# Reordered first loads, respaced projection and MLP pieces in the attention steps, and a relocated down-projection for one expert tile around the conditional

A Trainium2 kernel in Tile, reviewed for correctness before it was run.

## The reference

~~~python
import numpy as np
import jax
import jax.numpy as jnp
def _softmax(x, axis=-1):
    return jax.nn.softmax(x, axis=axis)
def _gelu(x):
    return jax.nn.gelu(x, approximate=True)
def _silu(x):
    return jax.nn.silu(x)
def _sigmoid(x):
    return jax.nn.sigmoid(x)
def _layernorm(x, axis=-1, eps=1e-05):
    m = jnp.mean(x, axis=axis, keepdims=True)
    v = jnp.var(x, axis=axis, keepdims=True)
    return (x - m) / jnp.sqrt(v + eps)
def _scatter_add(tgt, idx, src, axis=0):
    return tgt.at[idx].add(src)
def _segment_sum(src, seg, n):
    return jax.ops.segment_sum(src, seg, n)
kernel_name = 'mk_flamingo_gated_d1_seqx_r4_56dd21'
def setup_inputs(seed: int=0):
    np.random.seed(seed)
    _w = jnp.asarray
    def _rec_inputs():
        import jax
        import jax.numpy as jnp
        _rk = jax.random.key(seed)
        x = -0.0003929 + 0.9999 * jax.random.normal(jax.random.fold_in(_rk, 1), (4, 512, 256), jnp.float32)
        _lenS = 512 - jax.random.randint(jax.random.fold_in(_rk, 7), (4,), 0, max(1, 512 // 4) + 1, jnp.int32)
        _lenS2 = 1601 - jax.random.randint(jax.random.fold_in(_rk, 8), (4,), 0, max(1, 1601 // 4) + 1, jnp.int32)
        _ctx_768P = jax.random.normal(jax.random.fold_in(_rk, 11), (4, 16, 192), jnp.float32)
        _ctx_768c = jax.random.dirichlet(jax.random.fold_in(_rk, 511), 0.3 * jnp.ones((16,), jnp.float32), (4, 1601))
        _ctx_768t = jnp.einsum('bsk,bkd->bsd', _ctx_768c, _ctx_768P)
        _ctx_768t = _ctx_768t * jax.lax.rsqrt(jnp.mean(jnp.square(_ctx_768t)) + 1e-12) * 0.953939
        ctx_768 = -0.00055796 + 0.999787 * (_ctx_768t + 0.3 * jax.random.normal(jax.random.fold_in(_rk, 611), (4, 1601, 192), jnp.float32))
        _g = jax.random.normal(jax.random.fold_in(_rk, 9001), (2, 1), jnp.float32)
        _g = jnp.sign(_g) * jnp.maximum(jnp.abs(_g), 1.0) + (_g == 0) * 1.0
        g_xattn = _g[0]
        g_ffn = _g[1]
        return (x, ctx_768, g_xattn, g_ffn)
    x, ctx_768, g_xattn, g_ffn = _rec_inputs()
    def _L0_xattn_setup():
        import jax, jax.numpy as jnp
        import numpy as np
        IMAGE_DIM = 256
        TEXT_DIM = 192
        NUM_HEADS = 16
        HEAD_DIM = IMAGE_DIM // NUM_HEADS
        key = jax.random.key(seed)
        ks = jax.random.split(key, 14)
        B, N, M = (4, 1024, 128)
        s_img = 1.0 / np.sqrt(IMAGE_DIM)
        s_txt = 1.0 / np.sqrt(TEXT_DIM)
        s_ff = 1.0 / np.sqrt(2 * IMAGE_DIM)
        return {'x': jax.random.normal(ks[0], (B, N, IMAGE_DIM), jnp.float32), 'y': jax.random.normal(ks[1], (B, M, TEXT_DIM), jnp.float32), 'Wq': jax.random.normal(ks[2], (IMAGE_DIM, IMAGE_DIM), jnp.float32) * s_img, 'bq': jax.random.normal(ks[3], (IMAGE_DIM,), jnp.float32) * s_img, 'Wk': jax.random.normal(ks[4], (TEXT_DIM, IMAGE_DIM), jnp.float32) * s_txt, 'bk': jax.random.normal(ks[5], (IMAGE_DIM,), jnp.float32) * s_txt, 'Wv': jax.random.normal(ks[6], (TEXT_DIM, IMAGE_DIM), jnp.float32) * s_txt, 'bv': jax.random.normal(ks[7], (IMAGE_DIM,), jnp.float32) * s_txt, 'W1': jax.random.normal(ks[8], (IMAGE_DIM, 2 * IMAGE_DIM), jnp.float32) * s_img, 'b1': jax.random.normal(ks[9], (2 * IMAGE_DIM,), jnp.float32) * s_img, 'W2': jax.random.normal(ks[10], (2 * IMAGE_DIM, IMAGE_DIM), jnp.float32) * s_ff, 'b2': jax.random.normal(ks[11], (IMAGE_DIM,), jnp.float32) * s_ff}
    _L0_xattn_all = _L0_xattn_setup()
    _L0_xattn_in = {k: v for k, v in _L0_xattn_all.items() if k in ('Wq', 'bq', 'Wk', 'bk', 'Wv', 'bv', 'W1', 'b1', 'W2', 'b2')}
    del _L0_xattn_all
    def _L0_ffn_setup():
        import jax, jax.numpy as jnp
        import numpy as np
        B, S, H, I, E_ROUTED, TOP_K = (8, 512, 256, 512, 8, 2)
        def _expert(x, Wg, Wu, Wd):
            return jax.nn.silu(x @ Wg.T) * (x @ Wu.T) @ Wd.T
        key = jax.random.key(seed)
        ks = jax.random.split(key, 9)
        s = 0.02
        return {'x': jax.random.normal(ks[0], (B, S, H), dtype=jnp.float32), 'Wg_s': jax.random.normal(ks[1], (I, H), dtype=jnp.float32) * s, 'Wu_s': jax.random.normal(ks[2], (I, H), dtype=jnp.float32) * s, 'Wd_s': jax.random.normal(ks[3], (H, I), dtype=jnp.float32) * s, 'Wg': jax.random.normal(ks[4], (E_ROUTED, I, H), dtype=jnp.float32) * s, 'Wu': jax.random.normal(ks[5], (E_ROUTED, I, H), dtype=jnp.float32) * s, 'Wd': jax.random.normal(ks[6], (E_ROUTED, H, I), dtype=jnp.float32) * s, 'Wr': jax.random.normal(ks[7], (E_ROUTED, H), dtype=jnp.float32) * s, 'rb': jnp.zeros((E_ROUTED,), dtype=jnp.float32)}
    _L0_ffn_all = _L0_ffn_setup()
    _L0_ffn_in = {k: v for k, v in _L0_ffn_all.items() if k in ('Wg_s', 'Wu_s', 'Wd_s', 'Wg', 'Wu', 'Wd', 'Wr', 'rb')}
    del _L0_ffn_all
    return {'x': x, 'ctx_768': ctx_768, 'g_xattn': g_xattn, 'g_ffn': g_ffn, 'L0_xattn_Wq': _L0_xattn_in['Wq'], 'L0_xattn_bq': _L0_xattn_in['bq'], 'L0_xattn_Wk': _L0_xattn_in['Wk'], 'L0_xattn_bk': _L0_xattn_in['bk'], 'L0_xattn_Wv': _L0_xattn_in['Wv'], 'L0_xattn_bv': _L0_xattn_in['bv'], 'L0_xattn_W1': _L0_xattn_in['W1'], 'L0_xattn_b1': _L0_xattn_in['b1'], 'L0_xattn_W2': _L0_xattn_in['W2'], 'L0_xattn_b2': _L0_xattn_in['b2'], 'L0_ffn_Wg_s': _L0_ffn_in['Wg_s'], 'L0_ffn_Wu_s': _L0_ffn_in['Wu_s'], 'L0_ffn_Wd_s': _L0_ffn_in['Wd_s'], 'L0_ffn_Wg': _L0_ffn_in['Wg'], 'L0_ffn_Wu': _L0_ffn_in['Wu'], 'L0_ffn_Wd': _L0_ffn_in['Wd'], 'L0_ffn_Wr': _L0_ffn_in['Wr'], 'L0_ffn_rb': _L0_ffn_in['rb']}
def reference(x, ctx_768, g_xattn, g_ffn, L0_xattn_Wq, L0_xattn_bq, L0_xattn_Wk, L0_xattn_bk, L0_xattn_Wv, L0_xattn_bv, L0_xattn_W1, L0_xattn_b1, L0_xattn_W2, L0_xattn_b2, L0_ffn_Wg_s, L0_ffn_Wu_s, L0_ffn_Wd_s, L0_ffn_Wg, L0_ffn_Wu, L0_ffn_Wd, L0_ffn_Wr, L0_ffn_rb):
    import jax
    import jax.numpy as jnp
    def _L0_xattn_ref(x, y, Wq, bq, Wk, bk, Wv, bv, W1, b1, W2, b2):
        import jax, jax.numpy as jnp
        import numpy as np
        IMAGE_DIM = 256
        TEXT_DIM = 192
        NUM_HEADS = 16
        HEAD_DIM = IMAGE_DIM // NUM_HEADS
        B, N, _ = x.shape
        M = y.shape[1]
        q = (x @ Wq + bq).reshape(B, N, NUM_HEADS, HEAD_DIM)
        k = (y @ Wk + bk).reshape(B, M, NUM_HEADS, HEAD_DIM)
        v = (y @ Wv + bv).reshape(B, M, NUM_HEADS, HEAD_DIM)
        scale = 1.0 / np.sqrt(HEAD_DIM)
        scores = jnp.einsum('bnhd,bmhd->bhnm', q, k) * scale
        attn = jax.nn.softmax(scores, axis=-1)
        out = jnp.einsum('bhnm,bmhd->bnhd', attn, v).reshape(B, N, IMAGE_DIM)
        h = jax.nn.relu(out @ W1 + b1)
        return h @ W2 + b2
    def _L0_ffn_ref(x, Wg_s, Wu_s, Wd_s, Wg, Wu, Wd, Wr, rb):
        import jax, jax.numpy as jnp
        import numpy as np
        B, S, H, I, E_ROUTED, TOP_K = (8, 512, 256, 512, 8, 2)
        def _expert(x, Wg, Wu, Wd):
            return jax.nn.silu(x @ Wg.T) * (x @ Wu.T) @ Wd.T
        shared = _expert(x, Wg_s, Wu_s, Wd_s)
        logits = jnp.einsum('bsh,eh->bse', x, Wr) + rb
        probs = jax.nn.sigmoid(logits)
        scores, idx = jax.lax.top_k(probs, TOP_K)
        cw = (jax.nn.one_hot(idx, E_ROUTED, dtype=x.dtype) * scores[..., None]).sum(-2)
        out = shared
        for e in range(E_ROUTED):
            out = out + cw[..., e:e + 1] * _expert(x, Wg[e], Wu[e], Wd[e])
        return out
    x = x + jnp.tanh(g_xattn[0]) * _L0_xattn_ref(_layernorm(x, axis=-1), ctx_768, L0_xattn_Wq, L0_xattn_bq, L0_xattn_Wk, L0_xattn_bk, L0_xattn_Wv, L0_xattn_bv, L0_xattn_W1, L0_xattn_b1, L0_xattn_W2, L0_xattn_b2)
    x = x + jnp.tanh(g_ffn[0]) * _L0_ffn_ref(_layernorm(x, axis=-1), L0_ffn_Wg_s, L0_ffn_Wu_s, L0_ffn_Wd_s, L0_ffn_Wg, L0_ffn_Wu, L0_ffn_Wd, L0_ffn_Wr, L0_ffn_rb)
    return x
_drawn_inputs = setup_inputs
def setup_inputs(seed=0):
    import zlib
    import numpy as np
    out = dict(_drawn_inputs(seed))
    spreads = {'L0_ffn_rb': (0.0, 0.8)}
    factors = {'L0_xattn_bq': 8.0,
     'L0_xattn_bk': 64.0,
     'L0_ffn_Wg': 3.174,
     'L0_ffn_Wu': 3.135,
     'L0_ffn_Wd': 3.135,
     'L0_ffn_Wr': 3.669,
     'L0_ffn_Wg_s': 3.177,
     'L0_ffn_Wu_s': 2.908,
     'L0_ffn_Wd_s': 2.914}
    for name, (base, spread) in spreads.items():
        noise = np.random.default_rng([zlib.crc32(name.encode()), seed]).standard_normal(out[name].shape)
        drawn = base * np.exp(spread * noise) if base else spread * noise
        out[name] = jnp.asarray(drawn.astype(out[name].dtype))
    for name, factor in factors.items():
        out[name] = (out[name] * factor).astype(out[name].dtype)
    return out
~~~

## The kernel before

This version passed the check below.

Parts that the change does not touch are left out, as marked.

~~~python
from contextlib import ExitStack
import concourse.bass as bass
import concourse.tile as tile
from concourse import mybir
from concourse.masks import make_identity, make_upper_triangular
from concourse._compat import with_exitstack
FP = mybir.dt.float32
AF = mybir.ActivationFunctionType
ALU = mybir.AluOpType
AX = mybir.AxisListType
PSUM = bass.MemoryType.PSUM
P = 128
EPS = 1e-5
HD = 16
HS = 32
HPG = P // HS
TOP = 2
I32 = mybir.dt.int32
U32 = mybir.dt.uint32
BF = mybir.dt.bfloat16
@with_exitstack
def kernel_body(
# ... lines 23 to 25 left out
    ctxT: bass.AP,
    gates: bass.AP,
    wq: bass.AP,
    bq: bass.AP,
    wk: bass.AP,
    bk: bass.AP,
    wv: bass.AP,
    bv: bass.AP,
    w1: bass.AP,
    b1: bass.AP,
# ... lines 36 to 45 left out
):
    nc = tc.nc
    B, D, M = ctxT.shape
    NT, H = x.shape
    S = NT // B
    NTB = S // P
    G = wq.shape[1] // P
    NG = B * G
    NH = G * HPG
    KC = D // 2
    NKT = -(-M // P)
    NCH = 4
    CH = -(-M // NCH)
    chunks = [(c * CH, min(CH, M - c * CH)) for c in range(NCH)]
    NW = M // S
    assert S == NTB * P and NW * S < M and M - NW * S <= P and NTB * NW + 1 == NKT
    ktiles = [(t * P, min(P, M - t * P)) for t in range(NKT)]
    NE = wgT.shape[0]
    NR = NE - 1
    I = wgT.shape[2]
    NI = I // P
    NF = w1.shape[1] // P
    SCALE = 1.0 / HD**0.5
    const = ctx.enter_context(tc.tile_pool(name="const", bufs=1))
    resid = ctx.enter_context(tc.tile_pool(name="resid", bufs=1))
    ident = const.tile([P, P], FP, name="ident")
    make_identity(nc, ident)
    xs = []
    for b in range(B):
        xb = resid.tile([P, NTB, H], FP, name=f"xb{b}")
        xs.append(xb)
    def load_x(b, parts=1):
        n = NTB // parts
        for k in range(parts):
            r = b * S + k * n * P
            nc.sync.dma_start(
                out=xs[b][:, k * n : (k + 1) * n, :],
                in_=x[r : r + n * P, :].rearrange("(t p) h -> p t h", p=P),
            )
    x2T = resid.tile([P, 2, NT], FP, name="x2T")
    TILES = (TOP * NT + NR * (P - 1)) // P
# ... lines 87 to 89 left out
    lgt = resid.tile([P, NT // P, NR], FP, name="lgt")
# ... lines 91 to 101 left out
    gt = const.tile([P, 2], FP, name="gt")
    bq_t = const.tile([P, G], FP, name="bq_t")
    b1_t = const.tile([P, NF], FP, name="b1_t")
    rb_t = const.tile([P, NR], FP, name="rb_t")
    ord_t = const.tile([P, NR], FP, name="ord_t")
    wr_t = const.tile([P, 2, NR], FP, name="wr_t")
    w_sh = resid.tile([P, 6, I], FP, name="w_sh")
    last = ExitStack()
    p2 = last.enter_context(tc.tile_pool(name="p2", bufs=2))
    p1 = last.enter_context(tc.tile_pool(name="p1", bufs=1))
    w1_t = p1.tile([P, 2, NF * P], FP, name="w1_t")
    w2_t = p1.tile([P, NF, H], FP, name="w2_t")
    b2_t = p1.tile([P, H], FP, name="b2_t")
    xattn = ExitStack()
    sp2 = xattn.enter_context(tc.tile_pool(name="sp2", bufs=2, side="right"))
    sp1 = xattn.enter_context(tc.tile_pool(name="sp1", bufs=1, side="right"))
    esp = xattn.enter_context(tc.tile_pool(name="esp", bufs=10, side="right"))
    wq_t = sp1.tile([P, 2, G * P], FP, name="wq_t")
    wq_d = sp1.tile([P, 2, NH * HD], FP, name="wq_d")
    bq_d = sp1.tile([P, 2], FP, name="bq_d")
    bk_d = sp1.tile([P, 2], FP, name="bk_d")
    wk_t = sp1.tile([KC, 2, NH * HD], FP, name="wk_t")
    wv_t = sp1.tile([KC + 1, 2, G * P], FP, name="wv_t")
    ps_ms = ctx.enter_context(tc.tile_pool(name="ps_ms", bufs=1, space=PSUM))
    ps_av = ctx.enter_context(tc.tile_pool(name="ps_av", bufs=1, space=PSUM))
    ps_sc = xattn.enter_context(tc.tile_pool(name="ps_sc", bufs=3, space=PSUM))
    ps_mx = xattn.enter_context(tc.tile_pool(name="ps_mx", bufs=3, space=PSUM))
    ctx_t = sp1.tile([KC + 1, 2, M], FP, name="ctx_t")
    nc.vector.memset(ctx_t[KC : KC + 1, 1, :], 1.0)
    ks = [sp1.tile([P, M], FP, name=f"ks_{n}") for n in range(3)]
    qs = [sp1.tile([P, S], FP, name=f"qs_{n}") for n in range(2)]
    vs = [sp1.tile([P, NH, HS], FP, name=f"vs_{n}") for n in range(NKT + 2)]
    neg = sp1.tile([P, NTB, HPG, HS], FP, name="neg")
    nc.gpsimd.memset(ks[0][:, :S], 1.0)
    nc.gpsimd.memset(ks[0][:, S:], 1.0)
    for t in ks[1:]:
        nc.gpsimd.memset(t, 1.0)
    nc.gpsimd.memset(neg, 0.0)
    for n, t in enumerate(vs):
        engine = nc.gpsimd if n % 2 else nc.vector
        engine.memset(t[:, :, HD:], 1.0)
    def load_ctx(b, parts=((0, M),)):
        for o, n in parts:
            nc.sync.dma_start(
                out=ctx_t[:KC, :, o : o + n],
                in_=ctxT[b].rearrange("(c p) m -> p c m", p=KC)[:, :, o : o + n],
            )
    wk_slots = p1.tile([P, NF, S], FP, tag="hid", name="wk_slots")[:KC, :2, :]
    def without_gaps(dst, src, queue):
        for n in range(2):
            queue.dma_start(
                out=dst[n * HPG * HD : (n + 1) * HPG * HD, :],
                in_=src.rearrange("(j r) (h g) -> g j r h", r=HS, g=2)[n, :, :HD, :],
            )
    def first_loads():
        nc.scalar.dma_start(out=wk_slots, in_=wk.rearrange("(c p) n -> p c n", p=KC))
        load_x(0, 2)
        load_ctx(0, chunks[:2])
        nc.sync.dma_start(out=wq_t, in_=wq.rearrange("(c p) n -> p c n", p=P))
        load_ctx(0, chunks[2:])
        without_gaps(bk_d, bk, nc.scalar)
        nc.scalar.dma_start(out=bq_t, in_=bq)
        nc.scalar.dma_start(out=gt, in_=gates.partition_broadcast(P))
        nc.scalar.dma_start(
            out=wv_t[KC : KC + 1, 1, :], in_=bv.rearrange("(o n) -> o n", o=1)
        )
        nc.sync.dma_start(out=wv_t[:KC], in_=wv.rearrange("(c p) n -> p c n", p=KC))
    def other_loads():
        without_gaps(bq_d, bq, nc.sync)
        for b in range(1, B):
            load_x(b)
        for h in range(NH):
            nc.sync.dma_start(
# ... lines 175 to 178 left out
        nc.sync.dma_start(out=w2_t, in_=w2.rearrange("(c p) n -> p c n", p=P))
        nc.sync.dma_start(out=b2_t, in_=b2.partition_broadcast(P))
        nc.sync.dma_start(out=rb_t, in_=rb.partition_broadcast(P))
        nc.sync.dma_start(out=ord_t, in_=order.partition_broadcast(P))
        nc.sync.dma_start(out=wr_t, in_=wrT.rearrange("(c p) e -> p c e", p=P))
    tg = const.tile([P, 2], FP, name="tg")
    def ln_stats(mv, t, src):
        st = p2.tile([P, 6], FP, tag="bnst")
        nc.vector.bn_stats(st, src)
        nc.vector.bn_aggr(mv[:, t, :], st)
    mv1 = const.tile([P, NT // P, 2], FP, name="mv1")
    rstd1 = const.tile([P, NT // P], FP, name="rstd1")
    mv2 = const.tile([P, NT // P, 2], FP, name="mv2")
    rstd2 = const.tile([P, NT // P], FP, name="rstd2")
# ... lines 193 to 195 left out
    def side():
        if sides:
            sides.append(sides.pop(0))
            pool, tag = sides[0]
            return pool.tile([P, S], FP, tag=tag, name=tag)
        return ps_ms.tile([P, S], FP, tag="ms", name="ms")
    def rows(b):
        return slice(b * NTB, (b + 1) * NTB)
    def stats1(b, t):
        ln_stats(mv1, b * NTB + t, xs[b][:, t, :])
    def rstd_of(b, mv, rstd, engine):
        var = p2.tile([P, NTB], FP, tag="var")
        nc.vector.tensor_scalar(var, mv[:, rows(b), 1], EPS, None, ALU.add)
        first = p2.tile([P, NTB], I32, tag="first")
# ... lines 210 to 213 left out
        for n in range(3):
            sq = p2.tile([P, NTB], FP, tag="sq")
            engine.tensor_tensor(sq, y, y, ALU.mult)
            engine.tensor_tensor(sq, sq, var, ALU.mult)
            to = rstd[:, rows(b)]
            if engine is nc.vector:
                engine.scalar_tensor_tensor(to, sq, 1.5, y, ALU.add, ALU.mult)
            else:
                engine.tensor_scalar(sq, sq, 1.5, None, ALU.add)
                engine.tensor_tensor(to, y, sq, ALU.mult)
            y = to
    xn = {}
    def apply(b, mv, rstd, engine):
        xn[b] = p2.tile([P, NTB, H], FP, tag="xn", name=f"xn_{b}")
# ... lines 228 to 237 left out
    def turned(b, c, dst, ps):
        ps = side() if ps is None else ps
        for t in range(NTB):
            nc.tensor.transpose(
                ps[:, t * P : (t + 1) * P], xn[b][:, t, c * P : (c + 1) * P], ident
            )
        nc.scalar.copy(dst, ps)
    def make_xnT(b, c, ps=None):
        if c == 0:
            xnT[b] = sp1.tile([P, 2, S], FP, tag="xnT", name=f"xnT_{b}")
        turned(b, c, xnT[b][:, c, :], ps)
    def half_of(h):
        return slice(0, S) if h is None else slice(h * S // 2, (h + 1) * S // 2)
    def home_of(i):
        qT[i] = qs[i % 2]
        mxs[i] = sp2.tile([P, NTB, HPG, NCH], FP, tag="mxs", name=f"mxs_{i}")
    def first_q(i, ps=None):
        home_of(i)
        ps = side() if ps is None else ps
        for c in range(2):
            nc.tensor.matmul(
                ps,
                lhsT=wq_t[:, c, i * P : (i + 1) * P],
                rhs=xnT[0][:, c, :],
                start=(c == 0),
                stop=(c == 1),
            )
        nc.scalar.activation(qT[i], ps, AF.Identity, bias=bq_t[:, i : i + 1])
    def make_q(b, h2, h):
        ps = side()
        n = half_of(h)
        for c in range(2):
            nc.tensor.matmul(
                ps[:, n],
                lhsT=wq_d[:, c, h2 * P : (h2 + 1) * P],
                rhs=xnT[b][:, c, n],
                start=(c == 0),
                stop=(c == 1),
            )
        if not h:
            qd[b, h2] = sp1.tile([P, S], FP, tag="qd", name=f"qd_{b}_{h2}")
        nc.scalar.activation(
            qd[b, h2][:, n], ps[:, n], AF.Identity, bias=bq_d[:, h2 : h2 + 1]
        )
    def spread_q(i):
        b, g = divmod(i, G)
        home_of(i)
        for j in range(HPG):
            r = (g % 2 * HPG + j) * HD
            nc.sync.dma_start(
                out=qT[i][j * HS : j * HS + HD, :], in_=qd[b, g // 2][r : r + HD, :]
            )
    def make_k(b, h2, part, ps=None):
        if part == 0:
            kd[b, h2] = sp1.tile([P, M], FP, tag="kd", bufs=2, name=f"kd_{b}_{h2}")
        o, n = chunks[part]
        ps = side() if ps is None else ps
        for c in range(2):
            nc.tensor.matmul(
                ps[:, :n],
                lhsT=wk_t[:, c, h2 * P : (h2 + 1) * P],
                rhs=ctx_t[:KC, c, o : o + n],
                start=(c == 0),
                stop=(c == 1),
            )
        nc.scalar.activation(
            kd[b, h2][:, o : o + n], ps[:, :n], AF.Identity, bias=bk_d[:, h2 : h2 + 1]
        )
    def spread(i, queues=(nc.sync,), part=slice(0, M)):
        b, g = divmod(i, G)
        for j in range(HPG):
            r = (g % 2 * HPG + j) * HD
            queues[j % len(queues)].dma_start(
                out=ks[i % 3][j * HS : j * HS + HD, part], in_=kd[b, g // 2][r : r + HD, part]
            )
    def v_of(b, kt):
        return vs[(b * NKT + kt) % (NKT + 2)]
    def make_v(b, kt):
        o, n = ktiles[kt]
        ps = side()
        heads = wv_t.rearrange("p c (h d) -> p c h d", d=HS)
        for c in range(2):
            r = slice(0, KC + c)
            nc.tensor.matmul(
                ps[:n, : NH * HD],
# ... lines 323 to 326 left out
            )
        nc.scalar.copy(
            v_of(b, kt)[:n, :, :HD],
            ps[:n, : NH * HD].rearrange("p (h d) -> p h d", d=HD),
        )
    def slot_of(j):
        return slice(j * HS, (j + 1) * HS)
    REST = M - NW * S
    def maximum(i, u, j, ps, n=0):
        last = u == NTB * NW
        qb, c = (n, NW) if last else divmod(u, NW)
        nc.tensor.matmul(
            ps[:, n * REST : (n + 1) * REST] if last else ps,
            lhsT=qT[i][slot_of(j), qb * P : (qb + 1) * P],
            rhs=ks[i % 3][slot_of(j), c * S : min(c * S + S, M)],
            start=True,
            stop=True,
        )
    def reduce_max(i, u, j, ps):
        if u < NTB * NW:
            qb, c = divmod(u, NW)
            nc.vector.tensor_reduce(mxs[i][:, qb, j, c : c + 1], ps, AX.X, ALU.max)
        else:
            nc.vector.tensor_reduce(
                mxs[i][:, :, j, NW : NW + 1].rearrange("p t o -> p (t o)"),
# ... lines 352 to 355 left out
    def run(burst):
        made = []
        for first, then, at, j, pool, tag in burst:
            made.append(pool.tile([P, S], FP, tag=tag, name=tag))
            first(*at, j, made[-1])
        for n in range(1, NTB):
            for (first, then, at, j, pool, tag), ps in zip(burst, made):
                if first is maximum and at[1] == NTB * NW:
                    first(*at, j, ps, n)
        return [lambda b=b, ps=ps: b[1](*b[2], b[3], ps) for b, ps in zip(burst, made)]
    def negate(i):
# ... lines 367 to 374 left out
    def turn_neg(i):
        negT[i] = side()
        for t in range(NTB):
            nc.tensor.transpose(
                negT[i][:, t * P : (t + 1) * P],
                neg[:, t].rearrange("p j d -> p (j d)"),
                ident,
            )
    def qA_add(i):
        qA[i] = sp2.tile([P, S], FP, tag="qA", name=f"qA_{i}")
        nc.vector.tensor_tensor(qA[i], qT[i], negT[i], ALU.add)
    def score(i, kt, j, ps):
        o, n = ktiles[kt]
        r = slot_of(j)
# ... lines 389 to 392 left out
    def exponent(i, kt, j, ps):
        n = ktiles[kt][1]
        es[(i * NKT + kt) % 2, j] = esp.tile([P, S], FP, tag="es", name="es")
        nc.scalar.activation(es[(i * NKT + kt) % 2, j][:n], ps[:n], AF.Exp, scale=SCALE)
    av = {}
    def add_values(i, kt, h=None):
        b, g = divmod(i, G)
        if kt == 0:
            av[i] = ps_av.tile([P, S], FP, tag="av", name=f"av_{i}")
# ... lines 402 to 411 left out
        if kt == NKT - 1 and h != 0:
            avs[i] = p2.tile([P, S], FP, tag="avs", name=f"avs_{i}")
            nc.vector.tensor_copy(avs[i], av[i])
    def collect(i):
        b, g = divmod(i, G)
        if g % 2 == 0:
            oR[b] = p1.tile([P, S], FP, tag="oR", name=f"oR_{i}")
            oS[b] = p1.tile([P, S], FP, tag="oS", name=f"oS_{i}")
# ... lines 420 to 424 left out
    LOTS = 8
    def divide(b, h2, t):
        if h2 == t == 0:
            oT[b] = p1.tile([P, 2, S], FP, tag="oT", name=f"oT_{b}")
# ... lines 429 to 431 left out
    def normalize(i):
        b, g = divmod(i, G)
        if g == 2:
            toks[b] = p1.tile([P, NTB, P], FP, tag="oS", name=f"toks_{b}")
# ... lines 436 to 441 left out
        rec = p2.tile([P, NTB, HPG, 1], FP, tag="rec")
# ... lines 443 to 454 left out
    def make_oT(b):
        ps = side()
        for t in range(NTB):
            nc.tensor.transpose(ps[:, t * P : (t + 1) * P], toks[b][:, t, :], ident)
        nc.scalar.copy(oT[b][:, 1, :], ps)
    def mlp_in(b, f, h=None):
        if f == 0 and not h:
            hid[b] = p1.tile([P, NF, S], FP, tag="hid", name=f"hid_{b}")
        ps = side()
        n = half_of(h)
        for c in range(2):
            nc.tensor.matmul(
# ... lines 467 to 473 left out
    def mlp_out(b, t, h=None):
        ps = side()
        n = slice(0, H) if h is None else slice(h * H // 2, (h + 1) * H // 2)
        for f in range(NF):
            nc.tensor.matmul(
                ps[:, n],
                lhsT=hid[b][:, f, t * P : (t + 1) * P],
                rhs=w2_t[:, f, n],
                start=(f == 0),
                stop=(f == NF - 1),
            )
        if not h:
            ys[b, t] = p2.tile([P, H], FP, tag="y", name=f"y_{b}_{t}")
        nc.vector.tensor_tensor(ys[b, t][:, n], ps[:, n], b2_t[:, n], ALU.add)
    def residual(b, t):
        xt = xs[b][:, t, :]
        nc.vector.scalar_tensor_tensor(xt, ys[b, t], tg[:, 0:1], xt, ALU.mult, ALU.add)
        ln_stats(mv2, b * NTB + t, xt)
    def route(b, part):
        if part == 0:
            nc.sync.dma_start(
                out=rows_x[b * S : (b + 1) * S, :].rearrange("(t p) h -> p t h", p=P),
                in_=xn[b],
            )
        if part < 2:
            turned(b, part, x2T[:, part, b * S : (b + 1) * S], None)
            return
        ts = range(NTB // 2 * (part - 2), NTB // 2 * (part - 1))
        ps = side().rearrange("p (t e) -> p t e", t=NTB)[:, : len(ts), :NR]
        for n, t in enumerate(ts):
            tt = b * NTB + t
            for c in range(2):
                nc.tensor.matmul(
                    ps[:, n, :],
                    lhsT=x2T[:, c, tt * P : (tt + 1) * P],
                    rhs=wr_t[:, c, :],
                    start=(c == 0),
# ... lines 511 to 518 left out
    LAST = NG * NKT - 1
    late = {s: [] for s in range(-2, LAST + 1)}
    large = set()
    def put(where, i, kt, work, *args):
        if where is late and work not in (spread, spread_q, collect, divide, load_ctx, load_expert, stats1, rstd_of, apply, residual):
            large.add(i * NKT + kt)
        where[i * NKT + kt].append(lambda: work(*args))
    def put_all(i, kts, pieces):
        for kt, piece in zip(kts, pieces, strict=True):
            put(late, i, kt, *piece)
    for b in range(B):
        i = b * G
        nb = b + 1 if b + 1 < B else None
        for g in range(G):
            if i + g:
                put(late, i + g, *((1, normalize) if i + g == NG - 1 else (0, collect)), i + g - 1)
        if b:
            put_all(i, range(NCH), [(make_k, b, 1, part) for part in range(NCH)])
            put(late, i, NCH - 1, spread, i + 2)
            put_all(i, range(2, 2 + LOTS), [(divide, b - 1, 1, t) for t in range(LOTS)])
        put_all(i, (4, 5), [(make_q, b, 1, h) for h in range(2)])
        put(late, i, 5, spread_q, i + 2)
        put(late, i + 1, 0, spread, i + 3)
        put(late, i + 1, 2, spread_q, i + 3)
        if b:
            mlp = [(mlp_in, b - 1, n % NF, n // NF) for n in range(2 * NF)]
            put_all(i, (7, 8, 9, 10, 12), mlp[: NF + 1])
            put_all(i + 1, (0, 1, 2), mlp[NF + 1 :])
            for n in range(2 * NTB):
                put(late, i + 1, 3 + n, mlp_out, b - 1, n // 2, n % 2)
                if n % 2:
                    put(late, i + 1, 4 + n, residual, b - 1, n // 2)
            put(late, i + 1, 11, rstd_of, b - 1, mv2, rstd2, nc.gpsimd)
            put(late, i + 1, 11, apply, b - 1, mv2, rstd2, nc.gpsimd)
            put_all(i + 2, (8, 9, 10, 12), [(route, b - 1, n) for n in range(4)])
        put_all(i + 2, range(2, 2 + LOTS), [(divide, b, 0, t) for t in range(LOTS)])
        if nb:
            put(late, i, 4, load_ctx, nb)
            for t in range(NTB):
                put(late, i, 6 + t, stats1, nb, t)
            put(late, i + 1, 3, rstd_of, nb, mv1, rstd1, nc.gpsimd)
            put(late, i + 1, 3, apply, nb, mv1, rstd1, nc.gpsimd)
            if not b:
                put(late, i + 1, 8, load_expert, 0, w_sh)
            put_all(i + 2, range(NCH), [(make_k, nb, 0, part) for part in range(NCH)])
            put(late, i + 2, NCH - 1, spread, i + 4)
            put_all(i + 2, (4, 5), [(make_xnT, nb, c) for c in range(2)])
            put_all(i + 2, (6, 7), [(make_q, nb, 0, h) for h in range(2)])
            put(late, i + 2, 7, spread_q, i + 4)
            put(late, i + 3, 0, spread, i + 5)
            put(late, i + 3, 2, spread_q, i + 5)
            vals = [(make_v, nb, kt) for kt in range(NKT)]
            put_all(i + 1, (12,), vals[:1])
            put_all(i + 3, [kt for kt in range(NKT) if kt != NKT - 2], vals[1:])
    for n, kt in enumerate(range(NKT - NCH - 1, NKT)):
        put(late, 0, n - 2, make_v, 0, kt)
    def step(s):
        scores = divmod(s + 1, NKT) if 0 <= s + 1 <= LAST else None
        mi, u = divmod(s + 2, NKT)
        maxima = (mi + 1, u) if mi + 1 < NG else None
        turning = u == 0 and mi < NG
        halves = maxima and s > 0 and s % NKT and s not in large
        if turning:
            negate(mi)
        for half in range(2):
            burst = []
            for n in range(2):
                if scores and not maxima and not half:
                    burst.append((score, exponent, scores, 2 * n, ps_sc, "sc"))
                    burst.append((score, exponent, scores, 2 * n + 1, ps_mx, "mx"))
                if scores and maxima:
                    burst.append((score, exponent, scores, 2 * half + n, ps_sc, "sc"))
                if maxima:
                    burst.append((maximum, reduce_max, maxima, 2 - 2 * half + n, ps_mx, "mx"))
            empty = run(burst)
            if half and turning:
                qA_add(mi)
            for bank in empty:
                bank()
            if not half:
                if s >= 0:
                    add_values(*divmod(s, NKT), 0 if halves else None)
                if turning:
                    turn_neg(mi)
        if halves:
            add_values(*divmod(s, NKT), 1)
        for work in late[s]:
            work()
    with tc.manual_schedule(
        engines={
# ... lines 609 to 613 left out
    ):
        first_loads()
        warm = ps_av.tile([P, S], FP, tag="av", name="warm")
        for n in range(4):
            nc.tensor.matmul(warm, lhsT=ks[0][:, :P], rhs=ks[0][:, :S], start=True, stop=True)
        for c in range(2):
            nc.scalar.copy(
                wk_t[:, c, :].rearrange("p (h d) -> p h d", d=HD),
                wk_slots[:, c, :].rearrange("p (h d) -> p h d", d=HS)[:, :, :HD],
            )
        for t in range(NTB):
            stats1(0, t)
        rstd_of(0, mv1, rstd1, nc.vector)
        apply(0, mv1, rstd1, nc.vector)
        def first_k(part):
            pool, tag = (ps_mx, "mx") if part == NCH - 1 else (ps_sc, "sc")
            make_k(0, 0, part, ps=pool.tile([P, S], FP, tag=tag, name="k0"))
        first_k(0)
        first_k(1)
        spread(0, (nc.sync, nc.scalar), slice(0, 2 * CH))
        for c in range(2):
            make_xnT(0, c, ps_mx.tile([P, S], FP, tag="mx", name="xnT0"))
        first_k(2)
        first_q(0, ps_sc.tile([P, S], FP, tag="sc", name="q0"))
        first_k(3)
        spread(0, (nc.sync,), slice(2 * CH, M))
        spread(1)
        firsts = [qb * NW + c for c in range(NW) for qb in range(NTB)] + [NTB * NW]
        for n, u in enumerate(firsts):
            banks = [(ps_mx, "mx") if j % 2 else (ps_sc, "sc") for j in range(HPG)]
            for bank in run([(maximum, reduce_max, (0, u), j, *banks[j]) for j in range(HPG)]):
                bank()
            if n == 0:
                first_q(1)
            elif n <= NCH:
                make_k(0, 1, n - 1)
            else:
                make_v(0, n - NCH - 1)
            if n == NCH + 1:
                spread(2)
                other_loads()
                nc.scalar.activation(tg, gt, AF.Tanh)
                for c in range(2):
                    nc.scalar.copy(
                        wq_d[:, c, :].rearrange("p (h d) -> p h d", d=HD),
                        wq_t[:, c, :].rearrange("p (h d) -> p h d", d=HS)[:, :, :HD],
# ... lines 660 to 663 left out
    w_pool = ctx.enter_context(tc.tile_pool(name="w_pool", bufs=1, side="right"))
    up_pool = ctx.enter_context(tc.tile_pool(name="up_pool", bufs=2, side="right"))
    ps_g = ctx.enter_context(tc.tile_pool(name="ps_g", bufs=2, space=PSUM))
    ps_u = ctx.enter_context(tc.tile_pool(name="ps_u", bufs=2, space=PSUM))
    ps_o = ctx.enter_context(tc.tile_pool(name="ps_o", bufs=2, space=PSUM))
    w_all = w_pool.tile([P, NR, 6, I], FP, name="w_all")
# ... lines 670 to 672 left out
    def shared_pieces(b):
        hT, gp = {}, {}
        def half(f, ps, off):
            for c in range(2):
                nc.tensor.matmul(
                    ps,
                    lhsT=w_sh[:, off + c, f * P : (f + 1) * P],
                    rhs=x2T[:, c, b * S : (b + 1) * S],
                    start=(c == 0),
                    stop=(c == 1),
                )
        def gate(f):
            gp[f] = ps_g.tile([P, S], FP, tag="g", name="gp")
            half(f, gp[f], 0)
        def up(f):
            ps = ps_u.tile([P, S], FP, tag="u", name="up")
            half(f, ps, 2)
            sg = up_pool.tile([P, S], FP, tag="sg")
            nc.scalar.activation(sg, gp[f], AF.Silu)
            hT[f] = up_pool.tile([P, S], FP, tag="hT", name=f"hT_{b}_{f}", bufs=5)
            nc.vector.tensor_tensor(hT[f], sg, ps, ALU.mult)
        def down(t):
            op = ps_o.tile([P, H], FP, tag="o", name="op")
# ... lines 696 to 741 left out
    moe = ctx.enter_context(tc.tile_pool(name="moe", bufs=1, reuse_waits="tile"))
    work = ctx.enter_context(tc.tile_pool(name="work", bufs=2, reuse_waits="tile"))
    NTT = NT // P
    NJ = TOP * NTT
    shp = [P, NTT, NR]
    triu = moe.tile([P, P], FP, name="triu")
    make_upper_triangular(nc, triu, 1.0, diag=False)
    ones = moe.tile([P, P], FP, name="ones")
    nc.gpsimd.memset(ones, 1.0)
    steps_i = moe.tile([P, P], I32, name="steps_i")
    nc.gpsimd.iota(steps_i, pattern=[[1, P]], base=0, channel_multiplier=0)
    steps = moe.tile([P, P], FP, name="steps")
    nc.vector.tensor_copy(steps, steps_i)
    pair_i = moe.tile([P, NJ, 2], I32, name="pair_i")
    nc.gpsimd.iota(pair_i[:, :, 0], pattern=[[1, NJ]], base=-NJ, channel_multiplier=0)
    nc.gpsimd.iota(pair_i[:, :, 1], pattern=[[0, NJ]], base=0, channel_multiplier=1)
    pair = moe.tile([P, NJ, 2], BF, name="pair")
    nc.vector.tensor_copy(pair, pair_i)
    held = [moe.tile([P, 4, I], FP, name=f"held_{n}") for n in range(2)]
    xg = [moe.tile([P, H], FP, name=f"xg_{n}") for n in range(4)]
    for t in xg:
        nc.gpsimd.memset(t, 0.0)
    prob = moe.tile(shp, FP, name="prob")
    picks = [moe.tile(shp, FP, name=f"pick{k}") for k in range(TOP)]
    cw_all = moe.tile([P, NJ], FP, name="cw_all")
    cws = [cw_all[:, k * NTT : (k + 1) * NTT] for k in range(TOP)]
    tile_e = moe.tile([1, TILES], I32, name="tile_e")
    tiles_used = moe.tile([1, 1], I32, name="tiles_used")
    place = moe.tile([P, NJ], FP, name="place")
    at_tile = moe.tile([P, NJ], FP, name="at_tile")
    at_row = moe.tile([P, NJ], FP, name="at_row")
    dest = moe.tile([P, TILES], U32, name="dest")
    in_rows_w = moe.tile([P, TILES], U32, name="in_rows_w")
    wts = moe.tile([P, TILES], FP, name="wts")
    nc.gpsimd.memset(wts, 0.0)
    token = moe.tile([P, TILES], U32, name="token")
    hits = moe.tile(shp, FP, name="hits")
    both = moe.tile(shp, FP, name="both")
    def choose():
        ordb = ord_t.unsqueeze(1).to_broadcast(shp)
        nc.scalar.activation(prob, lgt, AF.Sigmoid)
        left = moe.tile(shp, FP, name="left")
        top = moe.tile([P, NTT, 1], FP, name="top")
# ... lines 785 to 795 left out
    def find_places():
        flat = both.rearrange("p t e -> p (t e)")
        before = ps_ms.tile([P, S], FP, tag="ms", name="before")[:, : NTT * NR]
        nc.tensor.matmul(before, lhsT=triu, rhs=flat, start=True, stop=True)
        total = ps_av.tile([P, S], FP, tag="av", name="total")[:, : NTT * NR]
        nc.tensor.matmul(total, lhsT=ones, rhs=flat, start=True, stop=True)
        tot = moe.tile(shp, FP, name="tot")
        nc.vector.tensor_copy(tot.rearrange("p t e -> p (t e)"), total)
        acc = [moe.tile(shp, FP, name=f"acc{k}") for k in range(2)]
# ... lines 805 to 814 left out
        full = moe.tile(wide, FP, name="full")
        marks = moe.tile([P, NTT], FP, name="marks")
# ... lines 817 to 823 left out
        used = moe.tile([P, NR], FP, name="used")
        nc.vector.tensor_reduce(used, full, AX.X, ALU.add)
        ends = [moe.tile([P, NR], FP, name=f"ends{k}") for k in range(2)]
# ... lines 827 to 832 left out
        base = moe.tile([P, NR], FP, name="base")
# ... lines 834 to 836 left out
        row = moe.tile(shp, FP, name="row")
# ... lines 838 to 859 left out
        past = moe.tile(owner, FP, name="past")
# ... lines 861 to 866 left out
        te = moe.tile([1, TILES], FP, name="te")
# ... lines 868 to 870 left out
    PART = 8
    whose = {}
    def prepare(part):
        js = slice(part * PART, (part + 1) * PART)
        if part == 0:
            whose[0] = ps_av.tile([P, S], FP, tag="av", name="whose")[:, : 2 * TILES]
# ... lines 877 to 879 left out
        in_row = work.tile(rows_of, BF, tag="in_row", name="in_row")
# ... lines 881 to 886 left out
        in_tile = work.tile(tiles_of, BF, tag="in_tile", name="in_tile")
# ... lines 888 to 893 left out
        values = work.tile(both_of, BF, tag="values", name="values")
# ... lines 895 to 900 left out
        return in_row, values
    def invert(part, in_row, values):
        for j in range(PART):
            at = part * PART + j
# ... lines 905 to 911 left out
    def addresses():
        d = moe.tile([P, TILES], FP, name="dest_f")
# ... lines 914 to 916 left out
        second = moe.tile([P, TILES], FP, name="second")
# ... lines 918 to 931 left out
    xT = {}
    hT2 = {}
    def fetch(i):
        if i < TILES:
            nc.gpsimd.indirect_dma_start(
                out=xg[i % 4],
                out_offset=None,
# ... lines 939 to 943 left out
    def fetch_weight(i):
        if i < TILES:
            nc.gpsimd.indirect_dma_start(
                out=wts[:, i : i + 1],
                out_offset=None,
# ... lines 949 to 953 left out
    def take(i):
        ps = ps_ms.tile([P, S], FP, tag="ms", name="tx")[:, :H].rearrange(
            "p (c n) -> p c n", n=P
        )
        for c in range(2):
            nc.tensor.transpose(ps[:, c, :], xg[i % 4][:, c * P : (c + 1) * P], ident)
        xT[i] = work.tile([P, 2, P], FP, tag="xT", name=f"xT_{i}")
        nc.scalar.copy(xT[i], ps)
    def hold(i, o, engine):
        if i < TILES:
            e = engine.value_load(tile_e[0:1, i : i + 1], min_val=0, max_val=NR - 1)
            at = engine.snap(e * (6 * I))
            (nc.scalar.copy if engine is nc.scalar else nc.vector.tensor_copy)(
                held[i % 2].rearrange("p c i -> p (c i)")[:, o * I : (o + 2) * I],
                w_flat[:, bass.ds(at + o * I, 2 * I)],
            )
    def half(i, ps, off):
# ... lines 971 to 979 left out
    def give(i):
        ps = ps_o.tile([P, H], FP, tag="o", name="y_ps")
        for f in range(NI):
            nc.tensor.matmul(
                ps,
                lhsT=hT2[i][:, f * P : (f + 1) * P],
                rhs=w_flat[:, bass.ds(owners[i] + 4 * I + f * H, H)],
                start=(f == 0),
                stop=(f == NI - 1),
            )
        y = work.tile([P, H], FP, tag="y", bufs=3)
        nc.vector.tensor_scalar(y, ps, wts[:, i : i + 1], None, ALU.mult)
        ins = nc.gpsimd.indirect_dma_start(
            out=rows_y,
            out_offset=bass.IndirectOffsetOnAxis(ap=dest[:, i : i + 1], axis=0),
# ... lines 995 to 1004 left out
    def run_tiles(first, end):
        for i in range(first, end):
            own(i)
            gp = ps_g.tile([P, I], FP, tag="g", name="gp")
            half(i, gp, 0)
            up = ps_u.tile([P, I], FP, tag="u", name="up")
            half(i, up, 2)
            sg = work.tile([P, I], FP, tag="sg")
            nc.scalar.activation(sg, gp, AF.Silu)
            hT2[i] = work.tile([P, I], FP, tag="hT2", name=f"hT2_{i}")
            nc.vector.tensor_tensor(hT2[i], sg, up, ALU.mult)
            if i + 1 < end:
                take(i + 1)
            fetch(i + 3)
            fetch_weight(i + 1)
            hold(i + 2, 0, nc.vector)
            hold(i + 2, 2, nc.scalar)
            if i > first:
                give(i - 1)
            elif i == 0:
                fill(1)
            if i == SURE - 2:
                n_used.append(nc.values_load(tiles_used, min_val=0, max_val=TILES))
    n_used = []
    SURE = TOP * NT // P + NR // 2 - 1
    with tc.manual_schedule(engines=every):
        choose()
        fill(3)
        finding = find_places()
        next(finding)
        fill(2)
        next(finding)
        ready = [prepare(0)]
        for _ in finding:
            pass
        fill(4)
        for part in range(NJ // PART):
            if part + 1 < NJ // PART:
                ready.append(prepare(part + 1))
            invert(part, *ready[part])
            hold(part // 2, part % 2 * 2, nc.scalar)
            if part + 1 < NJ // PART:
                fill(2)
        addresses()
# ... lines 1049 to 1051 left out
        fetch_weight(0)
        fill(5)
        take(0)
        fill(1)
        run_tiles(0, SURE)
        fill(1)
        give(SURE - 1)
    with tc.If(n_used[0] > SURE):
        with tc.manual_schedule(engines=every):
            take(SURE)
            run_tiles(SURE, TILES)
            give(TILES - 1)
    with tc.manual_schedule(
        engines={mybir.EngineType.PE, mybir.EngineType.DVE, mybir.EngineType.Pool}
    ):
# ... lines 1067 to 1079 left out
            nc.sync.dma_start(
                out=out[r : r + n * P, :].rearrange("(t p) h -> p t h", p=P),
                in_=xs[b][:, t : t + n, :],
            )
        def add(b, k):
            nc.vector.tensor_tensor(xs[b], xs[b], yk[b, k], ALU.add)
        fill(6)
        add(0, 0)
        fill(1)
        add(0, 1)
        store(0, 0)
        store(0, 2)
        fill(1)
# ... lines 1093 to 1110 left out
def _laid_out(inputs):
# ... lines 1112 to 1133 left out
    return {
        "x": a["x"].reshape(-1, a["x"].shape[-1]),
        "ctxT": a["ctx_768"].transpose(0, 2, 1),
        "gates": np.concatenate([a["g_xattn"], a["g_ffn"]]),
        "wq": slots(a["L0_xattn_Wq"]),
        "bq": columns(slots(a["L0_xattn_bq"])),
        "wk": slots(a["L0_xattn_Wk"]),
        "bk": columns(slots(a["L0_xattn_bk"], 1.0)),
        "wv": slots(a["L0_xattn_Wv"]),
        "bv": slots(a["L0_xattn_bv"], 1.0).reshape(-1),
        "w1": w1s.reshape(n, -1),
        "b1": columns(a["L0_xattn_b1"]),
# ... lines 1146 to 1155 left out
def kernel(**inputs):
# ... lines 1157 to 1161 left out
    for name, v in _laid_out(inputs).items():
        v = np.ascontiguousarray(v)
        arrays[f"in_{name}"] = v
        args.append(
            nc.dram_tensor(f"in_{name}", v.shape, mybir.dt.from_np(v.dtype), kind="ExternalInput").ap()
# ... lines 1167 to 1169 left out
    args.append(nc.dram_tensor("out", flat, FP, kind="ExternalOutput").ap())
# ... lines 1171 to 1175 left out
~~~

## The change

The change shortens stalls at three places. The first loads are reordered so that the first context chunk arrives sooner, and a small ScalarE copy runs early. Key and query projections of some batches are cut into smaller pieces and, for batch 3, the previous batch's MLP is moved to later steps, so that each step carries an even PE load. The down-projection of the last unconditional expert tile moves behind the `tc.If`, and its activations are parked in the dead `x2T` columns.

~~~diff
--- before.py
+++ after.py
@@ -73,11 +73,11 @@
     xs = []
     for b in range(B):
         xb = resid.tile([P, NTB, H], FP, name=f"xb{b}")
         xs.append(xb)
-    def load_x(b, parts=1):
+    def load_x(b, parts=1, which=None):
         n = NTB // parts
-        for k in range(parts):
+        for k in range(parts) if which is None else which:
             r = b * S + k * n * P
             nc.sync.dma_start(
                 out=xs[b][:, k * n : (k + 1) * n, :],
                 in_=x[r : r + n * P, :].rearrange("(t p) h -> p t h", p=P),
@@ -145,8 +145,9 @@
             nc.sync.dma_start(
                 out=ctx_t[:KC, :, o : o + n],
                 in_=ctxT[b].rearrange("(c p) m -> p c m", p=KC)[:, :, o : o + n],
             )
+    early = const.tile([P, 1], FP, name="early")
     wk_slots = p1.tile([P, NF, S], FP, tag="hid", name="wk_slots")[:KC, :2, :]
     def without_gaps(dst, src, queue):
         for n in range(2):
             queue.dma_start(
@@ -154,18 +155,17 @@
                 in_=src.rearrange("(j r) (h g) -> g j r h", r=HS, g=2)[n, :, :HD, :],
             )
     def first_loads():
         nc.scalar.dma_start(out=wk_slots, in_=wk.rearrange("(c p) n -> p c n", p=KC))
-        load_x(0, 2)
-        load_ctx(0, chunks[:2])
+        nc.scalar.copy(early, ident[:, :1])
+        load_x(0, 2, (0,))
+        load_ctx(0, chunks[:1])
+        load_x(0, 2, (1,))
+        load_ctx(0, chunks[1:2])
         nc.sync.dma_start(out=wq_t, in_=wq.rearrange("(c p) n -> p c n", p=P))
         load_ctx(0, chunks[2:])
         without_gaps(bk_d, bk, nc.scalar)
         nc.scalar.dma_start(out=bq_t, in_=bq)
-        nc.scalar.dma_start(out=gt, in_=gates.partition_broadcast(P))
-        nc.scalar.dma_start(
-            out=wv_t[KC : KC + 1, 1, :], in_=bv.rearrange("(o n) -> o n", o=1)
-        )
         nc.sync.dma_start(out=wv_t[:KC], in_=wv.rearrange("(c p) n -> p c n", p=KC))
     def other_loads():
         without_gaps(bq_d, bq, nc.sync)
         for b in range(1, B):
@@ -262,11 +262,11 @@
                 start=(c == 0),
                 stop=(c == 1),
             )
         nc.scalar.activation(qT[i], ps, AF.Identity, bias=bq_t[:, i : i + 1])
-    def make_q(b, h2, h):
+    def make_q(b, h2, h, of=2):
         ps = side()
-        n = half_of(h)
+        n = slice(h * S // of, (h + 1) * S // of)
         for c in range(2):
             nc.tensor.matmul(
                 ps[:, n],
                 lhsT=wq_d[:, c, h2 * P : (h2 + 1) * P],
@@ -286,12 +286,13 @@
             r = (g % 2 * HPG + j) * HD
             nc.sync.dma_start(
                 out=qT[i][j * HS : j * HS + HD, :], in_=qd[b, g // 2][r : r + HD, :]
             )
-    def make_k(b, h2, part, ps=None):
+    eighths = [(c * (CH // 2 + 1), min(CH // 2 + 1, M - c * (CH // 2 + 1))) for c in range(2 * NCH)]
+    def make_k(b, h2, part, ps=None, pieces=chunks):
         if part == 0:
             kd[b, h2] = sp1.tile([P, M], FP, tag="kd", bufs=2, name=f"kd_{b}_{h2}")
-        o, n = chunks[part]
+        o, n = pieces[part]
         ps = side() if ps is None else ps
         for c in range(2):
             nc.tensor.matmul(
                 ps[:, :n],
@@ -531,26 +532,37 @@
         nb = b + 1 if b + 1 < B else None
         for g in range(G):
             if i + g:
                 put(late, i + g, *((1, normalize) if i + g == NG - 1 else (0, collect)), i + g - 1)
-        if b:
+        if nb and b:
             put_all(i, range(NCH), [(make_k, b, 1, part) for part in range(NCH)])
             put(late, i, NCH - 1, spread, i + 2)
+        elif b:
+            pieces = [(make_k, b, 1, part, None, eighths) for part in range(2 * NCH)]
+            put_all(i, range(2 * NCH), pieces)
+            put(late, i, 2 * NCH - 1, spread, i + 2)
+        if b:
             put_all(i, range(2, 2 + LOTS), [(divide, b - 1, 1, t) for t in range(LOTS)])
-        put_all(i, (4, 5), [(make_q, b, 1, h) for h in range(2)])
-        put(late, i, 5, spread_q, i + 2)
+        q_at = (4, 5) if nb else (8, 9)
+        put_all(i, q_at, [(make_q, b, 1, h) for h in range(2)])
+        put(late, i, q_at[1], spread_q, i + 2)
         put(late, i + 1, 0, spread, i + 3)
         put(late, i + 1, 2, spread_q, i + 3)
         if b:
-            mlp = [(mlp_in, b - 1, n % NF, n // NF) for n in range(2 * NF)]
-            put_all(i, (7, 8, 9, 10, 12), mlp[: NF + 1])
-            put_all(i + 1, (0, 1, 2), mlp[NF + 1 :])
+            free = [(i, kt) for kt in ((7, 8, 9, 10, 12) if nb else (10, 12))]
+            free += [(i + 1, kt) for kt in range(NKT) if kt != NKT - 2 and (kt != NKT - 1 or not nb)]
+            free += [(i + 2, kt) for kt in range(3)]
+            free = iter(free)
+            for n in range(2 * NF):
+                put(late, *next(free), mlp_in, b - 1, n % NF, n // NF)
             for n in range(2 * NTB):
-                put(late, i + 1, 3 + n, mlp_out, b - 1, n // 2, n % 2)
+                at, kt = next(free)
+                put(late, at, kt, mlp_out, b - 1, n // 2, n % 2)
                 if n % 2:
-                    put(late, i + 1, 4 + n, residual, b - 1, n // 2)
-            put(late, i + 1, 11, rstd_of, b - 1, mv2, rstd2, nc.gpsimd)
-            put(late, i + 1, 11, apply, b - 1, mv2, rstd2, nc.gpsimd)
+                    put(late, *divmod(at * NKT + kt + 1, NKT), residual, b - 1, n // 2)
+            at = (i + 1, NKT - 2) if nb else (i + 2, 2)
+            put(late, *at, rstd_of, b - 1, mv2, rstd2, nc.gpsimd)
+            put(late, *at, apply, b - 1, mv2, rstd2, nc.gpsimd)
             put_all(i + 2, (8, 9, 10, 12), [(route, b - 1, n) for n in range(4)])
         put_all(i + 2, range(2, 2 + LOTS), [(divide, b, 0, t) for t in range(LOTS)])
         if nb:
             put(late, i, 4, load_ctx, nb)
@@ -559,12 +571,18 @@
             put(late, i + 1, 3, rstd_of, nb, mv1, rstd1, nc.gpsimd)
             put(late, i + 1, 3, apply, nb, mv1, rstd1, nc.gpsimd)
             if not b:
                 put(late, i + 1, 8, load_expert, 0, w_sh)
-            put_all(i + 2, range(NCH), [(make_k, nb, 0, part) for part in range(NCH)])
+            if b:
+                put_all(i + 2, range(NCH), [(make_k, nb, 0, part) for part in range(NCH)])
+                put_all(i + 2, (4, 5), [(make_xnT, nb, c) for c in range(2)])
+                put_all(i + 2, (6, 7), [(make_q, nb, 0, h) for h in range(2)])
+            else:
+                pieces = [(make_k, nb, 0, part, None, eighths) for part in range(2 * NCH)]
+                put_all(i + 1, range(2 * NCH), pieces)
+                put_all(i + 1, (8, 9), [(make_xnT, nb, c) for c in range(2)])
+                put_all(i + 2, (4, 5, 6, 7), [(make_q, nb, 0, h, 4) for h in range(4)])
             put(late, i + 2, NCH - 1, spread, i + 4)
-            put_all(i + 2, (4, 5), [(make_xnT, nb, c) for c in range(2)])
-            put_all(i + 2, (6, 7), [(make_q, nb, 0, h) for h in range(2)])
             put(late, i + 2, 7, spread_q, i + 4)
             put(late, i + 3, 0, spread, i + 5)
             put(late, i + 3, 2, spread_q, i + 5)
             vals = [(make_v, nb, kt) for kt in range(NKT)]
@@ -620,8 +638,12 @@
             nc.scalar.copy(
                 wk_t[:, c, :].rearrange("p (h d) -> p h d", d=HD),
                 wk_slots[:, c, :].rearrange("p (h d) -> p h d", d=HS)[:, :, :HD],
             )
+        nc.scalar.dma_start(out=gt, in_=gates.partition_broadcast(P))
+        nc.scalar.dma_start(
+            out=wv_t[KC : KC + 1, 1, :], in_=bv.rearrange("(o n) -> o n", o=1)
+        )
         for t in range(NTB):
             stats1(0, t)
         rstd_of(0, mv1, rstd1, nc.vector)
         apply(0, mv1, rstd1, nc.vector)
@@ -1010,9 +1032,12 @@
             up = ps_u.tile([P, I], FP, tag="u", name="up")
             half(i, up, 2)
             sg = work.tile([P, I], FP, tag="sg")
             nc.scalar.activation(sg, gp, AF.Silu)
-            hT2[i] = work.tile([P, I], FP, tag="hT2", name=f"hT2_{i}")
+            if i == SURE - 1:
+                hT2[i] = x2T[:, 0, :I]
+            else:
+                hT2[i] = work.tile([P, I], FP, tag="hT2", name=f"hT2_{i}")
             nc.vector.tensor_tensor(hT2[i], sg, up, ALU.mult)
             if i + 1 < end:
                 take(i + 1)
             fetch(i + 3)
@@ -1054,9 +1079,8 @@
         take(0)
         fill(1)
         run_tiles(0, SURE)
         fill(1)
-        give(SURE - 1)
     with tc.If(n_used[0] > SURE):
         with tc.manual_schedule(engines=every):
             take(SURE)
             run_tiles(SURE, TILES)
@@ -1082,8 +1106,9 @@
                 in_=xs[b][:, t : t + n, :],
             )
         def add(b, k):
             nc.vector.tensor_tensor(xs[b], xs[b], yk[b, k], ALU.add)
+        give(SURE - 1)
         fill(6)
         add(0, 0)
         fill(1)
         add(0, 1)
~~~

## The check

The check is the build for the chip, then a run in the instruction-level simulator with its race detector on. The run must end, and the outputs must be finite and agree with the reference within bounds. The ways it can end:

A. it passes
B. a data race: two accesses to the same memory (SBUF, PSUM or DRAM) that nothing orders, a PSUM bank conflict among them
C. a semaphore race: a wait that different increments can meet, or an increment or clear that is not ordered with a wait and can change what the wait sees
D. deadlock or hang: instructions wait on each other for ever, whether the build finds the cycle, the simulator stops, or the run times out
E. NaN or inf turns up in an output or on the way
F. wrong values: finite, but they differ from the reference by more than the check allows
G. a read of memory that was never written or still holds another tile's data, or an access out of bounds
H. the build refuses the kernel: no space, an operand or instruction that the hardware rules do not allow, or a check of the builder such as low-precision accumulation
I. the chip stops the program with an error

## The review, before the run

Sizes: B=4, S=512, M=1601, NKT=13, NG=16, CH=401, TOP·NT=4096, NR=8. Hence TILES=39 and SURE=35.

**Least trusted: `give(SURE - 1)` after the If.** `give(34)` ends in `nc.gpsimd.indirect_dma_start(out=rows_y, ...)`. The consumers of `rows_y` are the `yk[b, k]` tiles, which `add` sums into `xs[b]`.
- In the new text, only `fill(6)` stands between `give(SURE - 1)` and `add(0, 0)`. `fill` issues shared-expert pieces and `add` is a single `tensor_tensor`.
- So `yk[0, 0]` must be allocated and loaded in the omitted lines at the head of this block, before `def add`. They cannot sit before the If, because the If also scatters into `rows_y`.
- The old code issued `give(SURE - 1)` before the If, so those loads followed every scatter. Now they are traced before tile 34's scatter.
- Tile orders accesses by program order. It sees load then scatter, a WAR, and makes the scatter wait for the load. The schedule is race-free but stale. Leaving SP out of the manual engine set does not help, because no RAW edge exists.

Tile 34 is very unlikely to be empty. The used tiles are the sum of the per-expert ceilings. With roughly uniform remainders that is 35 or more about 97% of the time. Its rows of `rows_y` (up to 128) have no other writer, so the load reads scratch DRAM that was never written, which the simulator fills with NaN. Unless the check stops at that load, the NaN passes through `yk` into `xs[b]` and `out`. If the scratch held finite data, the result would be wrong values instead.

**Parking in `x2T[:, 0, :I]`.** Shape and dtype match `hT2`. Its readers are batch 0's routing, long finished, and batch 0's shared gate/up pieces. Twenty-two fill pieces are issued from `choose()` up to that write, against twelve per batch. This is safe if batch 0 goes first. `owners[34]`, `wts` and `dest` only have to survive the If.

**Key pieces.** `eighths` steps by 201 and the last piece is (1407, 194), so it covers 1601 exactly.
- Batch 1's first half of keys is made at (1,0..7) and spread at (2,3). Context for batch 1 is loaded at (0,4), after the last `make_v(0, ·)` at step 2.
- `kd[1,0]` takes the slot of `kd[0,0]`, whose spreads are over. `spread(3)` at (1,0) reads the other slot.
- For batch 3, keys run at (12,0..7), `spread(14)` at (12,7), queries at (12,8..9) and `spread_q(14)` at (12,9). The first maxima of group 14 come at (12,11). Safe.

**Query quarters.** `of=4` covers 0..512, and `qd` is allocated only at h=0. `spread_q(4)` is appended after the last quarter at (2,7). Safe.

**`xnT`.** The batch 1 tile is written at (1,8), after `make_q(0,1,·)` at (0,4..5). `apply` at (1,3) precedes it. Safe.

**MLP slots.** With `nb`, the iterator gives the old positions. For b=3 it offers 17 slots and 16 are used.
- `mlp_in` runs from (12,10) to (13,5), after the last `divide` at (12,9) and before `oT[3]` is allocated at (14,2).
- `mlp_out` ends at (14,1). The last residual is at (14,2), ahead of `rstd_of` and `apply` in the same list. Routing starts at (14,8). Safe.

**First loads.** The `which` loop loads both halves of x. The bias row of `wv_t` and `gt` are loaded later but still before `make_v` and the tanh. `early` reads only `ident`. Safe.

**PSUM, semaphores.** The new pieces use the same one-slot `ms` bank in program order. No manual semaphore is added and no slot cycle appears.

Chances: A 17%, B 7%, C 1%, D 2%, E 49%, F 14%, G 8%, H 1%, I 1%.

Forecast: E.

## The result

The version produced NaN or inf.

~~~text
NonfiniteError: rows_y_74 has 256 nan elements, 0.1953125%
~~~

## The repair

A later version passed the same check. Against the failing version:

~~~diff
--- before.py
+++ after.py
@@ -1082,18 +1082,19 @@
         fill(1)
     with tc.If(n_used[0] > SURE):
         with tc.manual_schedule(engines=every):
             take(SURE)
             run_tiles(SURE, TILES)
             give(TILES - 1)
     with tc.manual_schedule(
         engines={mybir.EngineType.PE, mybir.EngineType.DVE, mybir.EngineType.Pool}
     ):
+        give(SURE - 1)
         yk = {}
         for b in range(B):
             for k in range(TOP):
                 yk[b, k] = w_all[:, TOP * b + k, 0:2, :].rearrange(
                     "p c (k h) -> p (c k) h", h=H
                 )
                 r = k * NT + b * S
                 nc.sync.dma_start(
                     out=yk[b, k],
@@ -1101,19 +1102,18 @@
                 )
         def store(b, t, n=2):
             r = b * S + t * P
             nc.sync.dma_start(
                 out=out[r : r + n * P, :].rearrange("(t p) h -> p t h", p=P),
                 in_=xs[b][:, t : t + n, :],
             )
         def add(b, k):
             nc.vector.tensor_tensor(xs[b], xs[b], yk[b, k], ALU.add)
-        give(SURE - 1)
         fill(6)
         add(0, 0)
         fill(1)
         add(0, 1)
         store(0, 0)
         store(0, 2)
         fill(1)
         add(1, 0)
         add(1, 1)
~~~

## Which parts matter

Each of these was run through the same check:

- only the part of the repair at lines 1091 to 1091 (from `yk = {}`) of the failing version: passed the check
- only the part of the repair at lines 1110 to 1110 (from `give(SURE - 1)`) of the failing version: produced NaN or inf, as before

## Why

**The fault.** The change moves `give(SURE - 1)` from before `with tc.If(n_used[0] > SURE):` to the last block, where it stands after `add` is defined and before `fill(6)`. The diff of the repair shows what comes earlier in that block: the loop that builds `yk[b, k]` and issues `nc.sync.dma_start(out=yk[b, k], ...)` with `r = k * NT + b * S`. In the failing version every one of these loads comes, in code order, before the scatter of the last unconditional tile.

`SURE = TOP * NT // P + NR // 2 - 1` is 32 + 4 − 1 = 35, so the moved call is for tile 34. Its `nc.gpsimd.indirect_dma_start(out=rows_y, ...)` fills the rows of that tile's tokens. The loads, being earlier in code order, have no write of those rows to wait for. They read DRAM that nothing has written, and the simulator fills such memory with NaN.

**The numbers of the message.** A `yk[b, k]` tile is a view of `w_all[:, TOP * b + k, 0:2, :]`, which is 128 × 2 × 512 = 131072 elements, or 512 rows of `H` = 256. The message gives 256 NaN elements as 0.1953125%, and 256 / 131072 is exactly that. Measured against 4096 rows of 256, the share would be about 0.024%. So the count fits one load of 512 rows in which exactly one row was missing, if whole rows were missing. That tile 34 had that row follows from the code order and from the runs of parts.

**The repair.** It adds `give(SURE - 1)` ahead of `yk = {}` and deletes the later call.
- The added line alone passed. With it the scatter comes before the loads, and the loads find the row written. The check compares outputs with the reference, so this is a cure and not a silencing.
- The deletion alone gave NaN or inf as before. With no `give(34)` at all the result has the same class, which agrees with the late call coming too late to be of use.
- The deletion is therefore tidying. In the version with both calls the later one scatters the tile again after the loads, and the check still passed.

The added line keeps this part of the change, since `give(34)` still runs after the `tc.If`. The parking of `hT2[SURE - 1]` in `x2T[:, 0, :I]` stays and passes. So do the reordered first loads, the key and query pieces and the MLP placement; none of them has to do with this fault.

**A neighbouring suspicion.** The loads overwrite part of `w_all`, and `give` reads weights at `owners[i] + 4 * I + f * H`. If `owners[i]` is an expert's base in a layout of six chunks of `I`, that is chunks 4 and 5, while the loads write chunks 0 and 1. The late call would then not have read damaged weights.

**Not settled.** The message does not say which `(b, k)` load it was, or whether tile 34 had rows in other loads too. The lines after the scatter in `give` are left out, so the exact form of the dependency between scatter and load is not shown. The runs show only that code order decides. How far the NaN would have travelled beyond the named tensor is also not shown.

## On a chip

The same order would do harm on a chip: the loads would bring in whatever bytes the scratch `rows_y` held for tile 34's rows, and `add` would sum them into `xs[b]`, giving wrong outputs for those tokens, unless the bytes happen to be right, without any error having to be raised. This rests on the order in the code. What those bytes would be is not shown, and no chip run is shown.

## The review in hindsight

The forecast of E was right. The step that decided it was: "So `yk[0, 0]` must be allocated and loaded in the omitted lines at the head of this block, before `def add`." It was inferred from `add` being a single `tensor_tensor` and `fill` issuing other work, and the repair's diff confirms it. The next step, that a load traced before a scatter has no edge that makes it wait for it, gave the mechanism.

The review wrote that the NaN "passes through `yk` into `xs[b]` and `out`". That would follow from `add` and `store` if the load were let through, but in this run the NaN did not get that far: the tool named `rows_y_74`, so it objected at the scratch tensor. One small point went further than the code shown: the review stated "The schedule is race-free but stale" although the lines after `ins = nc.gpsimd.indirect_dma_start(` in `give` are left out. The result agrees with that statement but does not prove it.

The places cleared as safe, among them the `x2T` parking, the eighths, the query quarters and the MLP slots, all stay in the version that passed.

## What to carry to other kernels

When a producer is moved later in a kernel whose dependencies follow code order, list every reader of what it writes and check that each still comes after it. A reader left ahead is not made to wait, and here it showed up as NaN from unwritten scratch and not as a race. Bulk loads at the head of the next block are easy to miss, because the arithmetic that uses them stands further down. Compare the element count and percentage in the message with the size of each candidate transfer: here they matched one load of 512 rows and one missing row.
